# Four-direction selective scan layers over 64 by 64 images

A Trainium2 kernel in raw Bass, and a series of changes to it. Each change is traced through the code, then its result is given.

For each layer and image the kernel scans 192 channels in four directions, in chunks of 1024 positions with 24 scan units each. The Sync engine loads the rank rows, inputs and B and C rows of the next chunk while the current one runs. The Tensor engine forms the step sizes in `z`, spreads them over units and gathers outputs in `quad`; the Scalar engine takes exponentials and the pieces of the softplus; the Vector engine scans; Pool multiplies by C and finishes the softplus. The tiles of step sizes and of their products with the inputs are split into `hi` and `lo` parts for the Tensor engine. Every engine has its own instruction stream, and counted semaphores such as `lo_ok`, `du_ok` and `z_pe` order them.

## The inputs

The reference program's inputs, by name, type and shape:

~~~text
x: float32 [8, 64, 64, 96]
L0_conv_in_proj_w: float32 [384, 96]
L0_conv_conv_w: float32 [192, 1, 3, 3]
L0_conv_conv_b: float32 [192]
L0_conv_x_proj_w: float32 [152, 192]
L0_conv_dt_projs_w: float32 [768, 6]
L0_conv_A_logs: float32 [768, 16]
L0_conv_Ds: float32 [768]
L0_conv_dt_projs_bias: float32 [768]
L0_conv_norm_w: float32 [192]
L0_conv_norm_b: float32 [192]
L0_conv_out_proj_w: float32 [96, 192]
L1_conv_in_proj_w: float32 [384, 96]
L1_conv_conv_w: float32 [192, 1, 3, 3]
L1_conv_conv_b: float32 [192]
L1_conv_x_proj_weight: float32 [4, 38, 192]
L1_conv_dt_projs_weight: float32 [4, 192, 6]
L1_conv_dt_projs_bias: float32 [4, 192]
L1_conv_A_logs: float32 [768, 16]
L1_conv_Ds: float32 [768]
L1_conv_direction_Bs: float32 [4, 16]
L1_conv_pf_w1: float32 [32, 2]
L1_conv_pf_b1: float32 [32]
L1_conv_pf_w2: float32 [4, 32]
L1_conv_pf_b2: float32 [4]
L1_conv_ln_g: float32 [192]
L1_conv_ln_b: float32 [192]
L1_conv_out_proj_w: float32 [96, 192]
L2_conv_in_proj_w: float32 [384, 96]
L2_conv_conv_w: float32 [192, 1, 3, 3]
L2_conv_conv_b: float32 [192]
L2_conv_x_proj_weight: float32 [4, 38, 192]
L2_conv_dt_projs_weight: float32 [4, 192, 6]
L2_conv_dt_projs_bias: float32 [4, 192]
L2_conv_A_logs: float32 [768, 16]
L2_conv_Ds: float32 [768]
L2_conv_ln_gamma: float32 [192]
L2_conv_ln_beta: float32 [192]
L2_conv_out_proj_w: float32 [96, 192]
L3_conv_in_proj_w: float32 [384, 96]
L3_conv_conv_w: float32 [192, 1, 3, 3]
L3_conv_conv_b: float32 [192]
L3_conv_x_proj_weight: float32 [4, 38, 192]
L3_conv_dt_projs_weight: float32 [4, 192, 6]
L3_conv_dt_projs_bias: float32 [4, 192]
L3_conv_A_logs: float32 [768, 16]
L3_conv_Ds: float32 [768]
L3_conv_ln_gamma: float32 [192]
L3_conv_ln_beta: float32 [192]
L3_conv_out_proj_w: float32 [96, 192]
~~~

## The kernel

This version passes the check below. Parts that the changes do not touch are left out, as marked.

~~~python
from contextlib import ExitStack
import numpy as np
import concourse.bass as bass
from concourse import mybir
ALU = mybir.AluOpType
ACT = mybir.ActivationFunctionType
AX_X = mybir.AxisListType.X
F32 = mybir.dt.float32
F32R = mybir.dt.float32r
U32 = mybir.dt.uint32
P = 128
HH = WW = 64
L = HH * WW
DM = 96
DI = 192
DB = DI - P
K = 4
N = 16
R = 6
XD = R + 2 * N
G8 = P // N
UN = DI // G8
UA = P // G8
CH = 1024
NC = L // CH
SL = 512
NS = L // SL
BLK = L // P
RDA = 4
RH = 8
LEAD = 5
CREDIT = 32
PADW = WW + 2
LAYERS = [
    dict(name="L0_conv", xproj="x_proj_w", dtw="dt_projs_w", g="norm_w", b="norm_b", eps=1e-6, dirs=["n", "w", "rn", "rw"]),
    dict(name="L1_conv", xproj="x_proj_weight", dtw="dt_projs_weight", g="ln_g", b="ln_b", eps=1e-5, dirs=["g"] * 4),
    dict(name="L2_conv", xproj="x_proj_weight", dtw="dt_projs_weight", g="ln_gamma", b="ln_beta", eps=1e-5, dirs=["n", "w", "rn", "rw"]),
    dict(name="L3_conv", xproj="x_proj_weight", dtw="dt_projs_weight", g="ln_gamma", b="ln_beta", eps=1e-5, dirs=["n", "rn", "w", "rw"]),
]
def unit_place(t):
    if t < UA:
        return True, t % 4, t // 4
    return False, (t - UA) % 2, (t - UA) // 2
def by_columns(ap):
    return ap.rearrange("p (h w) -> p w h", w=WW)
def span(i, n):
    return slice(i * n, (i + 1) * n) if isinstance(i, int) else bass.ds(i * n, n)
def by_order(spec):
    d = spec["dirs"]
    return list(range(K)) if d[0] == "g" else [d.index(kind) for kind in ("n", "rn", "w", "rw")]
def build(nc, B, layers, t_in, out):
    ctx = ExitStack()
    with ctx:
        def sb(name, shape, dt=F32):
            return ctx.enter_context(nc.sbuf_tensor(name, shape, dt))
        def sem(name):
            return ctx.enter_context(nc.semaphore(name))
        def dram(name, shape):
            return nc.dram_tensor(name, shape, F32, kind="Internal").ap()
        stream = [dram(f"stream{i}", [B, DM, L]) for i in range(len(layers) - 1)]
        xs_d = dram("xs_by_direction", [K, DI, L])
        xd_d = dram("xproj_by_direction", [K, XD, L])
        xr_d = dram("xproj_reversed", [K, XD, L])
        y_d = dram("y_by_direction", [K, DI, L])
# ... lines 65 to 70 left out
        w_dt = sb("w_dt", [P, K * DI])
        rank = sb("rank", [P, CH])[:]
        a_neg = sb("a_neg", [P, K * UN])
        y_sum = sb("y_sumA", [P, L])[:], sb("y_sumB", [P, L])[:]
        vecA = sb("channel_vectorsA", [P, 16])
        vecB = sb("channel_vectorsB", [DB, 16])
        V_D, V_DTB, V_CB, V_G, V_B, V_DS = 0, 4, 8, 9, 10, 13
# ... lines 78 to 91 left out
        SHARED = 36 * CH
        with nc.sbuf_tensor("split_parts", [P, 12 * CH], F32R) as parts:
# ... lines 94 to 96 left out
        def place(n, start=None):
            if start is not None:
                at[0] = start
            a = arena[:, at[0]:at[0] + n]
            at[0] += n
            return a
# ... lines 103 to 144 left out
        ps = ctx.enter_context(nc.psum_tensor("banks", [P, 8, 512], F32))
        def bank(i, rows=P, cols=512, row0=0):
            return ps[row0:row0 + rows, i, 0:cols]
        ps_dt = ps[:, 0:2, :].rearrange("p a b -> p (a b)")
# ... lines 149 to 151 left out
            def __init__(self, c, m, k):
                self.c, self.m, self.k = (c, m, k) if not isinstance(c, int) else (None, 0, c * m + k)
            def __add__(self, n):
                return Count(self.c, self.m, self.k + n) if self.c is not None else Count(0, 0, self.k + n)
            def __sub__(self, n):
                return self + -n
            def __mul__(self, n):
                return Count(self.c, self.m * n, self.k * n) if self.c is not None else Count(0, 0, self.k * n)
        class Signal:
            def __init__(self, name, per, credit=CREDIT):
                self.h, self.per, self.credit = sem(name), per, credit
            def at(self, gb, n):
                b, g0 = gb
                n = n if isinstance(n, Count) else Count(0, 0, n)
                v = g0 * self.per + n.k + self.credit
                assert v >= 0
                if n.c is not None:
                    v = n.c * n.m + v
                return v if isinstance(b, int) else b * self.per + v
        CHK = K * NC
        CONV_ENDS = [4 * (i // 3) + (1, 2, 4)[i % 3] for i in range(3 * NS // 2)]
# ... lines 173 to 260 left out
        ready = [sum(2 + K if q else 4 for q in is_tab[:i + 1]) for i in range(len(layers))]
        def reverse(kind):
            return "r" in kind
        def stored(kind):
            return int("w" in kind)
        def place_of(c, kind):
            return c * -1 + (NC - 1) if reverse(kind) else c
        def x_tiles(tab, k):
            return (xs_one, xs_two)[k % 2 if tab else 0]
        def ln_eps(li, rows=P):
            return vecA[0:rows, 11:12] if layers[li]["eps"] == 1e-6 else vecA[0:rows, 12:13]
        def per_layer():
            for i, spec in enumerate(layers):
                yield i, spec, i * B, spec["dirs"][0] == "g"
        def loaded(eng, li, b, c, k):
            s, one = (ld_mix, (2 + 2 * K) * 16) if mixed[li] else (ld_all, 64)
            alike = sum(q == mixed[li] for q in mixed[:li])
            eng.wait_ge(s[k % 2].h, s[k % 2].at((b, alike * B), Count(c, 2 * one, (k // 2 + 1) * one)))
        def nxt(c, k):
            return (c, k + 1) if k < K - 1 else (c + 1, 0)
        def chunks(eng, body):
            with eng.Fori(0, NC - 1) as c:
                for k in range(K):
                    body(c, k, False)
            for k in range(K):
                body(NC - 1, k, k == K - 1)
        def uno(c, k, t):
            return Count(c, K * UN, k * UN + t)
        def cno(c, k):
            return Count(c, K, k)
        def passed(eng):
            eng.sem_inc(step_done[eng], 1)
        def credit(eng, *signals):
            for s in signals:
                eng.sem_inc(s.h, CREDIT)
        @block.sync
        def _(sp):
# ... lines 298 to 301 left out
            for li, spec, g0, tab in per_layer():
# ... lines 303 to 316 left out
                for j, k in enumerate(by_order(spec)):
                    for dst, rows in ((w_xpA, slice(0, P)), (w_xpB, slice(P, DI))):
                        loads.append((dst[:, j * XD:(j + 1) * XD], t_in[nm + spec["xproj"]][rows, k * XD:(k + 1) * XD]))
                if tab:
                    loads += [(dir_b[R:R + N, :], t_in[nm + "direction_Bs"]),
# ... lines 322 to 328 left out
                with sp.Fori(0, B) as b:
                    gb, tb, nb = (b, g0), (b, 0), (b, g0 - B * sum(is_tab[:li]))
                    sp.dma_start(x_in[0:DM, :], src_x[b]).then_inc(x_ld.h, 16)
                    if tab:
# ... lines 333 to 335 left out
                        for k in range(K):
# ... lines 337 to 340 left out
                            sp.wait_ge(xp_dve.h, xp_dve.at(gb, (k + 1) * NS))
                            sp.dma_start(xd_d[k], xdt_tab[k % 2][0:XD, :]).then_inc(tab_st[k % 2].h, 16)
                        stores = [(q, tb, 96) for q in tab_st]
                    else:
# ... lines 345 to 347 left out
                        for o in range(2):
# ... lines 349 to 353 left out
                            sp.wait_ge(xp_dve.h, xp_dve.at(gb, 2 * (o + 1) * NS))
                            for j, k in enumerate(by_order(spec)[2 * o:2 * o + 2]):
                                sp.dma_start(xd_d[k], xdt[o][j * XD:(j + 1) * XD, :]).then_inc(pre_st[o].h, 16)
                                if mixed[li]:
                                    sp.dma_start(xr_d[k], xdr[o][j * XD:(j + 1) * XD, :]).then_inc(xr_st.h, 16)
                        stores = [(q, nb, 64) for q in pre_st] + ([(xr_st, tb, 64)] if mixed[li] else [])
                    for q, base, n in stores:
                        sp.wait_ge(q.h, q.at(base, n))
                        passed(sp)
                    ld = ld_mix if mixed[li] else ld_all
                    def load(c, k):
                        par = k % 2
                        sp.wait_ge(z_pe.h, z_pe.at(gb, cno(c, k) * 2))
                        passed(sp)
                        sp.wait_ge(ev.h, ev.at(gb, (cno(c, k) - 1) * 2))
                        passed(sp)
                        sp.wait_ge(pr.h, pr.at(gb, (cno(c, k) - 1) * UN))
                        passed(sp)
                        sp.wait_ge(du_ok.h, du_ok.at(gb, cno(c, k) * 2))
                        passed(sp)
                        kind = spec["dirs"][k]
                        cols = span(place_of(c, kind), CH)
                        src, (xA, xB) = k if tab else stored(kind), x_tiles(tab, k)
                        sp.dma_start(rank[0:R, :], xd_d[k, 0:R, cols]).then_inc(ld_r.h, 16)
                        sp.dma_start(xA, xs_d[src, 0:P, cols]).then_inc(ld[par].h, 16)
                        sp.dma_start(xB[0:DB, :], xs_d[src, P:DI, cols]).then_inc(ld[par].h, 16)
                        for dst, row in ((bt[par], R), (ct[par], R + N)):
                            if mixed[li]:
                                for m in range(K):
                                    alike = reverse(spec["dirs"][m]) == reverse(kind)
                                    src = (xd_d if alike else xr_d)[m, row:row + N, cols].unsqueeze(1).broadcast_to([N, G8 // K, CH])
                                    sp.dma_start(dst[m:P:K, :], src).then_inc(ld[par].h, 16)
                            else:
                                src = xd_d[k, row:row + N, cols].unsqueeze(1).broadcast_to([N, G8, CH])
                                sp.dma_start(dst, src).then_inc(ld[par].h, 16)
                    def body(c, k, last):
                        if not last:
                            load(*nxt(c, k))
                        if last:
                            sp.wait_ge(lo_ok.h, lo_ok.at(gb, CHK * 3))
                            passed(sp)
                            sp.dma_start(x_all[0:DM, :], src_x[b]).then_inc(x_again.h, 16)
                        if not tab:
                            return
                        cols = span(c, CH)
                        sp.wait_ge(ev.h, ev.at(gb, cno(c, k) * 2 + 1))
                        passed(sp)
                        sp.dma_start(y_d[k, 0:P, cols], yoA).then_inc(stA.h, 16)
                        sp.wait_ge(ev.h, ev.at(gb, cno(c, k) * 2 + 2))
                        passed(sp)
                        sp.dma_start(y_d[k, P:DI, cols], yoB[0:DB, :]).then_inc(stB.h, 16)
                    load(0, 0)
                    chunks(sp, body)
# ... lines 407 to 430 left out
        def _(pe):
# ... lines 432 to 434 left out
            for li, spec, g0, tab in per_layer():
# ... lines 436 to 449 left out
                with pe.Fori(0, B) as b:
# ... lines 451 to 456 left out
                    def conv(i, outs):
                        if i >= 4:
                            pe.wait_ge(cv_act.h, cv_act.at(gb, CONV_ENDS[i - 4]))
                        for tap in range(9):
                            dy, dx = divmod(tap, 3)
                            for p0, m, d0, s in outs:
                                mm = pe.matmul(bank(i % 4, m, SL, p0), w_conv[:, tap * DI + d0:tap * DI + d0 + m],
                                               xn_img[:, s * rows + dy:s * rows + dy + rows, dx:dx + WW],
                                               start=tap == 0, stop=tap == 8)
                        mm.then_inc(cv_pe.h, 1)
                    def xproj(o, s, A, B):
                        i = o * NS + s
                        if i >= 4:
                            pe.wait_ge(xp_dve.h, xp_dve.at(gb, 2 * (i - 3)))
                        out_rows, w = bank(4 + i % 4, 2 * XD), slice(2 * o * XD, 2 * (o + 1) * XD)
                        pe.matmul(out_rows, w_xpA[:, w], A, start=True, stop=False)
                        pe.matmul(out_rows, w_xpB[:, w], B, start=False, stop=True).then_inc(xp_pe.h, 2)
                    def xproj_rows(pair):
                        pe.wait_ge(cv_act.h, cv_act.at(gb, CONV_ENDS[3 * pair + 2]))
                        for s in (2 * pair, 2 * pair + 1):
                            cols = slice(s * SL, (s + 1) * SL)
                            xproj(0, s, xcA[:, cols], xcB[0:DB, cols])
# ... lines 479 to 501 left out
                    for k in range(K if tab else 0):
# ... lines 503 to 505 left out
                        for m in range(NS):
                            i = k * NS + m
                            if m >= 2:
                                pe.wait_ge(pm_cpA.h, pm_cpA.at(tb, i - 1))
                                pe.wait_ge(pm_cpB.h, pm_cpB.at(tb, i - 1))
                            elif k:
                                pe.wait_ge(pm_dve.h, pm_dve.at(gb, k))
                                pe.wait_ge(pm_act.h, pm_act.at(gb, k))
# ... lines 514 to 535 left out
                    def z(c, k, half, spread_so_far):
                        if half == 0:
                            pe.wait_ge(ld_r.h, ld_r.at(gb, (cno(c, k) + 1) * 16))
                        d0, m = (0, P) if half == 0 else (P, DB)
                        pe.wait_ge(ex.h, ex.at(gb, spread_so_far))
                        for h in range(2):
                            mm = pe.matmul(ps_dt[0:m, h * SL:(h + 1) * SL], w_dt[:, k * DI + d0:k * DI + d0 + m],
                                           rank[:, h * SL:(h + 1) * SL], start=True, stop=True)
                        mm.then_inc(z_pe.h, 1)
                    z_at = (6, 12)
                    def spread_rows(dst, tile, par, group, part):
                        for h in range(2):
                            for j, src in enumerate((hi[tile][par], lo[tile][par])):
                                v = (group * 4 + part) * P
                                mm = pe.matmul(dst[:, h * SL:(h + 1) * SL], spread_r[:, v:v + P],
                                               src[:, h * SL:(h + 1) * SL], start=j == 0, stop=j == 1)
                        return mm
                    def unit(c, k, t, z_before=None):
                        first, rg, part = unit_place(t)
                        u = uno(c, k, t)
                        if t == 0:
                            pe.wait_ge(lo_ok.h, lo_ok.at(gb, cno(c, k) * 3 + 2))
                        if t == UA:
                            pe.wait_ge(lo_ok.h, lo_ok.at(gb, cno(c, k) * 3 + 3))
                        for what in ("dt", "du") if z_before is None else ("du", "dt"):
                            if what == "dt":
                                pe.wait_ge(ex.h, ex.at(gb, u))
                                if z_before is not None:
                                    pe.wait_ge(z_act.h, z_act.at(gb, z_before))
                                spread_rows(ps_dt, "dtA" if first else "mixB", k % 2, rg, part).then_inc(dt_f.h, 1)
                            else:
                                pe.wait_ge(sc.h, sc.at(gb, u - 1))
                                spread_rows(ps_du[t % 2], "duA" if first else "mixB", k % 2,
                                            rg if first else 2 + rg, part).then_inc(du_f.h, 1)
                    def quad(c, k, m):
                        pe.wait_ge(pr.h, pr.at(gb, uno(c, k, 4 * m + 4)))
                        if m == 0:
                            pe.wait_ge(ev.h, ev.at(gb, cno(c, k) * 2))
                        if m == 4:
                            pe.wait_ge(ev.h, ev.at(gb, cno(c, k) * 2 + 1))
                        for h in range(2):
                            for t in range(4 * m, 4 * m + 4):
                                _, rg, part = unit_place(t)
                                mm = pe.matmul(ps_y[32 * rg:32 * rg + 32, h * SL:(h + 1) * SL],
                                               gather8[:, part * 32:(part + 1) * 32],
                                               state[t % RH][:, h * SL:(h + 1) * SL], start=part == 0, stop=part == 3)
                        mm.then_inc(yq.h, 1)
                    def body(c, k, last):
                        for t in range(LEAD, UN if last else UN + LEAD):
                            if t < UN:
                                z_before = None
                                if not last and t - 1 in z_at:
                                    z_before = cno(*nxt(c, k)) * 2 + z_at.index(t - 1) + 1
                                unit(c, k, t, z_before)
                            else:
                                unit(*nxt(c, k), t - UN)
                            if not last and t in z_at:
                                z(*nxt(c, k), z_at.index(t), uno(c, k, t + 1))
                            if t >= 7 and t % 4 == 3:
                                quad(c, k, t // 4 - 1)
                        if last:
                            quad(c, k, 5)
                    for half in range(2):
                        z(0, 0, half, 0)
                        pe.wait_ge(z_act.h, z_act.at(gb, half + 1))
                    for t in range(LEAD):
                        unit(0, 0, t)
                    chunks(pe, body)
                    if tab:
                        for i in range(K * BLK // 2):
                            k, m = divmod(i, BLK // 2)
# ... lines 607 to 673 left out
        def _(act):
            credit(act, gn_act, cv_act, pm_act, pm_cpB, ys0, ex, ca, z_act, sp_a, sp_e, sp_w, sp_l, hi_ok,
                   zz_act, sq_act, ln_act, rs_act, af, yt_act)
            for li, spec, g0, tab in per_layer():
# ... lines 678 to 688 left out
                with act.Fori(0, B) as b:
# ... lines 690 to 723 left out
                    def decays(c, k, t):
                        u = uno(c, k, t)
                        act.wait_ge(dt_f.h, dt_f.at(gb, u + 1))
                        act.wait_ge(sc.h, sc.at(gb, u - RDA + 1))
                        act.activation(decay[(t) % RDA], ps_dt, ACT.Exp,
                                       scale=a_neg[:, k * UN + t:k * UN + t + 1]).then_inc(ex.h, 1)
                    def keep(c, k, t):
                        act.wait_ge(sc.h, sc.at(gb, uno(c, k, t) + 1))
                        end = 0 if reverse(spec["dirs"][k]) else CH - 1
                        act.activation(carry[:, k * UN + t:k * UN + t + 1], state[t % RH][:, end:end + 1],
                                       ACT.Copy).then_inc(ca.h, 1)
                    def soft(c, k, half, step):
                        m, vec = (P, vecA) if half == 0 else (DB, vecB)
                        n = cno(c, k) * 2 + half
                        bias = vec[:, V_DTB + k:V_DTB + k + 1]
                        if step == 0:
                            act.wait_ge(z_pe.h, z_pe.at(gb, n + 1))
                            act.wait_ge(sp_r.h, sp_r.at(gb, n))
                            act.wait_ge(sp_l.h, sp_l.at(gb, n))
                            act.activation(wz[0:m, :], ps_dt[0:m, :], ACT.Identity, bias=bias).then_inc(z_act.h, 1)
                        elif step == 1:
                            act.wait_ge(z_act.h, z_act.at(gb, n + 1))
                            act.wait_ge(lo_ok.h, lo_ok.at(gb, cno(c, k) * 3))
                            act.activation(rz[half][0:m, :], wz[0:m, :], ACT.Relu)
                            act.activation(az[half][0:m, :], wz[0:m, :], ACT.Abs).then_inc(sp_a.h, 1)
                        elif step == 2:
                            act.wait_ge(sp_a.h, sp_a.at(gb, n + 1))
                            act.activation(az[half][0:m, :], az[half][0:m, :], ACT.Exp, scale=-1.0).then_inc(sp_e.h, 1)
                        elif step == 3:
                            act.wait_ge(sp_e.h, sp_e.at(gb, n + 1))
                            act.activation(wz[0:m, :], az[half][0:m, :], ACT.Identity, bias=1.0).then_inc(sp_w.h, 1)
                        else:
                            act.wait_ge(sp_w.h, sp_w.at(gb, n + 1))
                            act.wait_ge(dt_ok.h, dt_ok.at(gb, n))
                            act.activation(lz[0:m, :], wz[0:m, :], ACT.Ln).then_inc(sp_l.h, 1)
                    def split(c, k, i):
                        s = (dt_ok, du_ok, du_ok)[i]
                        act.wait_ge(s.h, s.at(gb, cno(c, k) * 2 + (1, 1, 2)[i]))
                        act.activation(hi[("dtA", "duA", "mixB")[i]][k % 2], (rz[0], az[0], rz[1])[i], ACT.Copy).then_inc(hi_ok.h, 1)
                    steps = {6: (soft, 0, 0), 7: (soft, 0, 1), 8: (soft, 0, 2), 9: (soft, 0, 3), 10: (soft, 0, 4),
                             12: (soft, 1, 0), 13: (soft, 1, 1), 14: (soft, 1, 2), 15: (soft, 1, 3), 19: (soft, 1, 4),
                             20: (split, 0), 21: (split, 1), 26: (split, 2)}
                    def body(c, k, last):
                        for t in range(LEAD, UN + (2 if last else LEAD)):
                            if t < UN:
                                decays(c, k, t)
                            elif not last:
                                decays(*nxt(c, k), t - UN)
                            if t - 2 < UN:
                                keep(c, k, t - 2)
                            else:
                                keep(*nxt(c, k), t - 2 - UN)
                            if not last and t in steps:
                                fn, *args = steps[t]
                                fn(*nxt(c, k), *args)
                    act.wait_ge(xp_dve.h, xp_dve.at(gb, K * NS))
                    for q, base, n in ([(q, tb, 96) for q in tab_st] if tab else
                                       [(q, nb, 64) for q in pre_st] + ([(xr_st, tb, 64)] if mixed[li] else [])):
                        act.wait_ge(q.h, q.at(base, n))
                    for half in range(2):
                        for step in range(5):
                            soft(0, 0, half, step)
                        for i in ((0, 1), (2,))[half]:
                            split(0, 0, i)
                    for t in range(LEAD):
                        decays(0, 0, t)
                        if t >= 2:
                            keep(0, 0, t - 2)
                    chunks(act, body)
                    if tab:
                        for i in range(K * BLK // 2):
                            k, m = divmod(i, BLK // 2)
                            if m == 0 and k >= 2:
                                act.wait_ge(ys_st[k % 2].h, ys_st[k % 2].at(tb, k // 2 * BLK * 16))
                            act.wait_ge(yt_pe.h, yt_pe.at(tb, i + 1))
# ... lines 799 to 812 left out
                    for s in range(NS + 2):
                        if s < NS:
                            act.wait_ge(yc.h, yc.at(gb, s + 1))
                            if s >= 2:
                                act.wait_ge(va_pe.h, va_pe.at(gb, s - 1))
                            cols = slice(s * SL, (s + 1) * SL)
                            act.activation(sq[s % 2][:, 0:SL], y_sum[0][:, cols], ACT.Square)
                            act.activation(sq[s % 2][0:DB, SL:2 * SL], y_sum[1][0:DB, cols], ACT.Square).then_inc(sq_act.h, 1)
                        v = s - 1
                        if 0 <= v < NS:
# ... lines 823 to 829 left out
                        if 0 <= a < NS:
                            act.wait_ge(yn.h, yn.at(gb, a + 1))
                            cols = slice(a * SL, (a + 1) * SL)
                            for m, yy, vec in ((P, y_sum[0], vecA), (DB, y_sum[1], vecB)):
                                ins = act.activation(yy[0:m, cols], yy[0:m, cols], ACT.Identity,
                                                     scale=vec[:, V_G:V_G + 1], bias=vec[:, V_B:V_B + 1])
                            ins.then_inc(af.h, 1)
        @block.vector
        def _(dve):
# ... lines 839 to 848 left out
            for li, spec, g0, tab in per_layer():
# ... lines 850 to 876 left out
                with dve.Fori(0, B) as b:
# ... lines 878 to 931 left out
                    def unit(c, k, t):
                        u = uno(c, k, t)
                        if t == 0:
                            loaded(dve, li, b, c, k)
                        dve.wait_ge(du_f.h, du_f.at(gb, u + 1))
                        dve.tensor_tensor(ps_du[t % 2], ps_du[t % 2], bt[k % 2], ALU.mult).then_inc(dbu.h, 1)
                        dve.wait_ge(ex.h, ex.at(gb, u + 1))
                        dve.wait_ge(yq.h, yq.at(gb, cno(c, k) * 6 + (t // 4 - 1)))
                        dve.wait_ge(dbu.h, dbu.at(gb, u + 1))
                        col = k * UN + t
                        way = slice(None, None, -1 if reverse(spec["dirs"][k]) else 1)
                        dve.tensor_tensor_scan(state[t % RH][:, way], decay[t % RDA][:, way], ps_du[t % 2][:, way], carry[:, col:col + 1],
                                               ALU.mult, ALU.add).then_inc(sc.h, 1)
                    def out_y(c, k, half):
                        n, m, kind = cno(c, k), (P, DB)[half], spec["dirs"][k]
                        dve.wait_ge(yq.h, yq.at(gb, n * 6 + (4 if half == 0 else 6)))
                        if tab:
                            st, o, vec = ((stA, yoA, vecA), (stB, yoB, vecB))[half]
                            dve.wait_ge(st.h, st.at(tb, n * 16))
                            dve.scalar_tensor_tensor(o[0:m, :], x_tiles(tab, k)[half][0:m, :], vec[:, V_D + k:V_D + k + 1],
                                                     ps_y[0:m, :], ALU.mult, ALU.add).then_inc(ev.h, 1)
                        else:
                            dve.wait_ge(ys0.h, ys0.at(nb, 2))
                            dve.wait_ge(ev.h, ev.at(gb, n * 2))
                            lines = span(place_of(c, kind), CH // WW)
                            image = y_sum[half][0:m, :].rearrange("p (h w) -> p h w" if stored(kind) == 0 else "p (h w) -> p w h", w=WW)
                            dve.tensor_tensor(image[:, lines, :], image[:, lines, :],
                                              ps_y[0:m, :].rearrange("p (a b) -> p a b", b=WW), ALU.add).then_inc(ev.h, 1)
                    def rest(c, k, half):
                        n, m = cno(c, k) * 2 + half, (P, DB)[half]
                        dve.wait_ge(sp_w.h, sp_w.at(gb, n + 1))
                        dve.scalar_tensor_tensor(az[half][0:m, :], wz[0:m, :], -1.0, az[half][0:m, :], ALU.add, ALU.subtract).then_inc(sp_r.h, 1)
                    def du_b(c, k):
                        dve.wait_ge(dt_ok.h, dt_ok.at(gb, cno(c, k) * 2 + 2))
                        loaded(dve, li, b, c, k)
                        dve.tensor_tensor(rz[1][DB:P, :], rz[1][0:DB, :], x_tiles(tab, k)[1][0:DB, :], ALU.mult).then_inc(du_ok.h, 1)
                    def norm_again(dst):
                        dve.wait_ge(x_again.h, x_again.at(gb, 16))
                        dve.wait_ge(du_f.h, du_f.at(gb, (CHK - 1) * UN))
                        dve.tensor_scalar(dst[0:DM, :], x_all[0:DM, :], gn_v[:, 4:5], gn_v[:, 7:8],
                                          ALU.subtract, ALU.mult).then_inc(xg_ok.h, 1)
                    def body(c, k, last):
                        for t in range(LEAD, UN if last else UN + LEAD):
                            if t < UN:
                                unit(c, k, t)
                            else:
                                unit(*nxt(c, k), t - UN)
                            if not last:
                                if t == 8:
                                    rest(*nxt(c, k), 0)
                                if t == 14:
                                    rest(*nxt(c, k), 1)
                                if t == 23:
                                    du_b(*nxt(c, k))
                            if t == 22:
                                out_y(c, k, 0)
                            if last and t == 16 and not tab:
                                norm_again(xg)
                        out_y(c, k, 1)
                    rest(0, 0, 0)
                    rest(0, 0, 1)
                    du_b(0, 0)
                    for t in range(LEAD):
                        unit(0, 0, t)
                    chunks(dve, body)
                    if tab:
                        dve.wait_ge(yr_ld.h, yr_ld.at(tb, K * 16))
                        norm_again(xg_tab)
                        dve.tensor_tensor(ytok[0], ytok[0], ytok[1], ALU.add).then_inc(yr_ad.h, 1)
                        dve.tensor_tensor(ytok[2], ytok[2], ytok[3], ALU.add).then_inc(yr_ad.h, 1)
                        dve.wait_ge(yr_ad.h, yr_ad.at(tb, 2))
# ... lines 1003 to 1010 left out
                    for s in range(NS + 4):
                        if s < NS:
                            dve.wait_ge(mu_pe.h, mu_pe.at(gb, s + 1))
                            cols = slice(s * SL, (s + 1) * SL)
                            for m, yy in ((P, y_sum[0]), (DB, y_sum[1])):
                                ins = dve.tensor_tensor(yy[0:m, cols], yy[0:m, cols], bank(6 + s % 2, m), ALU.subtract)
                            ins.then_inc(yc.h, 1)
                        v = s - 2
                        if 0 <= v < NS:
                            dve.wait_ge(rs_act.h, rs_act.at(gb, v + 1))
                            cols = slice(v * SL, (v + 1) * SL)
                            for m, yy in ((P, y_sum[0]), (DB, y_sum[1])):
                                ins = dve.tensor_tensor(yy[0:m, cols], yy[0:m, cols], rs[v % 3][0:m, :], ALU.mult)
                            ins.then_inc(yn.h, 1)
                        o = s - 4
# ... lines 1026 to 1030 left out
        def _(pool):
            credit(pool, xz, pr, sp_s, dt_ok, du_ok, lo_ok, gt)
            pool.wait_ge(const_in, 96)
            for li, spec, g0, tab in per_layer():
                pool.wait_ge(wts_ok, ready[li])
                with pool.Fori(0, B) as b:
# ... lines 1037 to 1052 left out
                    def unit(c, k, t):
                        pool.wait_ge(ca.h, ca.at(gb, uno(c, k, t) + 1))
                        pool.tensor_tensor(state[t % RH], state[t % RH], ct[k % 2], ALU.mult).then_inc(pr.h, 1)
                    def soft(c, k, half, step):
                        m, n = (P, DB)[half], cno(c, k) * 2 + half
                        if step == 0:
                            pool.wait_ge(sp_r.h, sp_r.at(gb, n + 1))
                            pool.tensor_tensor(rz[half][0:m, :], rz[half][0:m, :], az[half][0:m, :], ALU.subtract).then_inc(sp_s.h, 1)
                        elif step == 1:
                            pool.wait_ge(sp_l.h, sp_l.at(gb, n + 1))
                            pool.wait_ge(sp_s.h, sp_s.at(gb, n + 1))
                            pool.tensor_tensor(rz[half][0:m, :], rz[half][0:m, :], lz[0:m, :], ALU.add).then_inc(dt_ok.h, 1)
                        else:
                            pool.wait_ge(dt_ok.h, dt_ok.at(gb, n + 1))
                            loaded(pool, li, b, c, k)
                            pool.tensor_tensor(az[half][0:m, :], rz[half][0:m, :], x_tiles(tab, k)[0], ALU.mult).then_inc(du_ok.h, 1)
                    def split(c, k, i):
                        tile = ("dtA", "duA", "mixB")[i]
                        pool.wait_ge(hi_ok.h, hi_ok.at(gb, cno(c, k) * 3 + i + 1))
                        pool.tensor_tensor(lo[tile][k % 2], (rz[0], az[0], rz[1])[i], hi[tile][k % 2].bitcast(F32),
                                           ALU.subtract).then_inc(lo_ok.h, 1)
                    steps = {8: (soft, 0, 0), 10: (soft, 0, 1), 12: (soft, 0, 2), 14: (soft, 1, 0), 18: (soft, 1, 1),
                             19: (split, 0), 20: (split, 1), 24: (split, 2)}
                    def body(c, k, last):
                        for t in range(LEAD, UN if last else UN + LEAD):
                            if t < UN:
                                unit(c, k, t)
                            else:
                                unit(*nxt(c, k), t - UN)
                            if not last and t in steps:
                                fn, *args = steps[t]
                                fn(*nxt(c, k), *args)
                    for fn, *args in ((soft, 0, 0), (soft, 0, 1), (soft, 0, 2), (split, 0), (split, 1),
                                      (soft, 1, 0), (soft, 1, 1), (split, 2)):
                        fn(0, 0, *args)
                    for t in range(LEAD):
                        unit(0, 0, t)
                    chunks(pool, body)
                    if tab:
                        for k in range(K):
                            pool.wait_ge(yt_act.h, yt_act.at(tb, (k + 1) * BLK // 2))
                            passed(pool)
                            for blk in range(BLK):
# ... lines 1096 to 1100 left out
                    for s in range(NS):
                        pool.wait_ge(af.h, af.at(gb, s + 1))
                        pool.wait_ge(zz_act.h, zz_act.at(gb, 2 * NS))
                        cols = slice(s * SL, (s + 1) * SL)
                        for m, yy, zz in ((P, y_sum[0], zsA), (DB, y_sum[1], zsB)):
                            ins = pool.tensor_tensor(yy[0:m, cols], yy[0:m, cols], zz[0:m, cols], ALU.mult)
                        ins.then_inc(gt.h, 1)
def scan_orders():
# ... lines 1109 to 1169 left out
def kernel(**inputs):
# ... lines 1171 to 1174 left out
    for name, a in {**{n: laid_out(n, v) for n, v in inputs.items()}, **constants()}.items():
        arrays["in_" + name] = a
        t_in[name] = nc.dram_tensor("in_" + name, a.shape, mybir.dt.from_np(a.dtype), kind="ExternalInput").ap()
    B = arrays["in_x"].shape[0]
    out = nc.dram_tensor("out_x", [B, DM, L], F32, kind="ExternalOutput").ap()
# ... lines 1180 to 1183 left out
~~~

## The check

Each version is built for the chip and then run in the instruction-level simulator with its race detector on. The run must end, and the outputs must be finite and agree with the reference within bounds. A version can fail by a data race (a PSUM bank conflict among them), a semaphore race, a deadlock, NaN or inf, wrong values, a read of memory that it has not written, or a refusal by the build. The simulator fills memory that was never written with NaN and refuses most reads of bytes that still belong to an earlier tile.

## Change 1, to the kernel above

~~~diff
--- before.py
+++ after.py
@@ -743,7 +743,7 @@
                             act.activation(wz[0:m, :], ps_dt[0:m, :], ACT.Identity, bias=bias).then_inc(z_act.h, 1)
                         elif step == 1:
                             act.wait_ge(z_act.h, z_act.at(gb, n + 1))
-                            act.wait_ge(lo_ok.h, lo_ok.at(gb, cno(c, k) * 3))
+                            act.wait_ge(lo_ok.h, lo_ok.at(gb, cno(c, k) * 3 + half - 1))
                             act.activation(rz[half][0:m, :], wz[0:m, :], ACT.Relu)
                             act.activation(az[half][0:m, :], wz[0:m, :], ACT.Abs).then_inc(sp_a.h, 1)
                         elif step == 2:
~~~

The change lowers the `lo_ok` count that the Scalar engine awaits before the `Relu` and `Abs` of `soft` by one for half 0 and leaves half 1's count as it was. Two things are to be checked: whether every earlier reader of `rz[0]` and `az[0]` has finished at the lower count, and whether the writes of `rz[1]` and `az[1]` still follow the `split` that reads `rz[1]`.

Let n be `cno(c, k)`. Pool's `split` raises `lo_ok` three times a chunk, for `split` 0, 1 and 2 in that order (steps 19, 20 and 24), so 3n - 1 stands for `split` 1 of chunk n - 1. The Trainium skill's "GPSIMD Engine Reference" has each core take instructions one after another and an instruction complete only when all eight cores have; that count therefore covers `split` 0 and Pool's earlier `soft` steps too. Pool's `split` also awaits `hi_ok` for its own index, so the Scalar copies of `rz[0]` and `az[0]` are finished. The one `split` not covered picks `rz[1]` from `(rz[0], az[0], rz[1])[i]`.

Half 1 gives 3n + 1 - 1 = 3n, which is `split` 2 of chunk n - 1. Its `hi_ok` wait covers the Scalar copy of `rz[1]`, and of the readers of `az[1]`, Pool's `soft` step 0 precedes it in Pool's order and itself awaits `rest` through `sp_r`. For n = 0 the value is 31 with `CREDIT`, so `assert v >= 0` holds. A lower count adds no wait.

Verdict: it passes the check.

Result: the version passed the check.

## Change 2, to the kernel above

This one passes the check and is taken as given; a later change starts from it.

~~~diff
--- before.py
+++ after.py
@@ -29,6 +29,13 @@
 RDA = 4
 RH = 8
 LEAD = 5
+Z_AT = (6, 12)
+ACT_STEPS = {6: [("soft", 0, 0)], 7: [("soft", 0, 1)], 8: [("soft", 0, 2)], 9: [("soft", 0, 3)], 10: [("soft", 0, 4)],
+             12: [("soft", 1, 0)], 13: [("soft", 1, 1)], 14: [("soft", 1, 2)], 15: [("soft", 1, 3)], 19: [("soft", 1, 4)],
+             20: [("split", 0)], 21: [("split", 1)], 26: [("split", 2)]}
+REST_AT, DU_B_AT, OUT_A_AT = (8, 14), 23, 22
+POOL_STEPS = {8: [("soft", 0, 0)], 10: [("soft", 0, 1)], 12: [("soft", 0, 2)], 14: [("soft", 1, 0)], 18: [("soft", 1, 1)],
+              19: [("split", 0)], 20: [("split", 1)], 24: [("split", 2)]}
 CREDIT = 32
 PADW = WW + 2
 LAYERS = [
@@ -542,7 +549,6 @@
                             mm = pe.matmul(ps_dt[0:m, h * SL:(h + 1) * SL], w_dt[:, k * DI + d0:k * DI + d0 + m],
                                            rank[:, h * SL:(h + 1) * SL], start=True, stop=True)
                         mm.then_inc(z_pe.h, 1)
-                    z_at = (6, 12)
                     def spread_rows(dst, tile, par, group, part):
                         for h in range(2):
                             for j, src in enumerate((hi[tile][par], lo[tile][par])):
@@ -584,13 +590,13 @@
                         for t in range(LEAD, UN if last else UN + LEAD):
                             if t < UN:
                                 z_before = None
-                                if not last and t - 1 in z_at:
-                                    z_before = cno(*nxt(c, k)) * 2 + z_at.index(t - 1) + 1
+                                if not last and t - 1 in Z_AT:
+                                    z_before = cno(*nxt(c, k)) * 2 + Z_AT.index(t - 1) + 1
                                 unit(c, k, t, z_before)
                             else:
                                 unit(*nxt(c, k), t - UN)
-                            if not last and t in z_at:
-                                z(*nxt(c, k), z_at.index(t), uno(c, k, t + 1))
+                            if not last and t in Z_AT:
+                                z(*nxt(c, k), Z_AT.index(t), uno(c, k, t + 1))
                             if t >= 7 and t % 4 == 3:
                                 quad(c, k, t // 4 - 1)
                         if last:
@@ -760,9 +766,6 @@
                         s = (dt_ok, du_ok, du_ok)[i]
                         act.wait_ge(s.h, s.at(gb, cno(c, k) * 2 + (1, 1, 2)[i]))
                         act.activation(hi[("dtA", "duA", "mixB")[i]][k % 2], (rz[0], az[0], rz[1])[i], ACT.Copy).then_inc(hi_ok.h, 1)
-                    steps = {6: (soft, 0, 0), 7: (soft, 0, 1), 8: (soft, 0, 2), 9: (soft, 0, 3), 10: (soft, 0, 4),
-                             12: (soft, 1, 0), 13: (soft, 1, 1), 14: (soft, 1, 2), 15: (soft, 1, 3), 19: (soft, 1, 4),
-                             20: (split, 0), 21: (split, 1), 26: (split, 2)}
                     def body(c, k, last):
                         for t in range(LEAD, UN + (2 if last else LEAD)):
                             if t < UN:
@@ -773,9 +776,8 @@
                                 keep(c, k, t - 2)
                             else:
                                 keep(*nxt(c, k), t - 2 - UN)
-                            if not last and t in steps:
-                                fn, *args = steps[t]
-                                fn(*nxt(c, k), *args)
+                            for what, *args in () if last else ACT_STEPS.get(t, ()):
+                                (soft if what == "soft" else split)(*nxt(c, k), *args)
                     act.wait_ge(xp_dve.h, xp_dve.at(gb, K * NS))
                     for q, base, n in ([(q, tb, 96) for q in tab_st] if tab else
                                        [(q, nb, 64) for q in pre_st] + ([(xr_st, tb, 64)] if mixed[li] else [])):
@@ -977,13 +979,13 @@
                             else:
                                 unit(*nxt(c, k), t - UN)
                             if not last:
-                                if t == 8:
+                                if t == REST_AT[0]:
                                     rest(*nxt(c, k), 0)
-                                if t == 14:
+                                if t == REST_AT[1]:
                                     rest(*nxt(c, k), 1)
-                                if t == 23:
+                                if t == DU_B_AT:
                                     du_b(*nxt(c, k))
-                            if t == 22:
+                            if t == OUT_A_AT:
                                 out_y(c, k, 0)
                             if last and t == 16 and not tab:
                                 norm_again(xg)
@@ -1071,17 +1073,14 @@
                         pool.wait_ge(hi_ok.h, hi_ok.at(gb, cno(c, k) * 3 + i + 1))
                         pool.tensor_tensor(lo[tile][k % 2], (rz[0], az[0], rz[1])[i], hi[tile][k % 2].bitcast(F32),
                                            ALU.subtract).then_inc(lo_ok.h, 1)
-                    steps = {8: (soft, 0, 0), 10: (soft, 0, 1), 12: (soft, 0, 2), 14: (soft, 1, 0), 18: (soft, 1, 1),
-                             19: (split, 0), 20: (split, 1), 24: (split, 2)}
                     def body(c, k, last):
                         for t in range(LEAD, UN if last else UN + LEAD):
                             if t < UN:
                                 unit(c, k, t)
                             else:
                                 unit(*nxt(c, k), t - UN)
-                            if not last and t in steps:
-                                fn, *args = steps[t]
-                                fn(*nxt(c, k), *args)
+                            for what, *args in () if last else POOL_STEPS.get(t, ()):
+                                (soft if what == "soft" else split)(*nxt(c, k), *args)
                     for fn, *args in ((soft, 0, 0), (soft, 0, 1), (soft, 0, 2), (split, 0), (split, 1),
                                       (soft, 1, 0), (soft, 1, 1), (split, 2)):
                         fn(0, 0, *args)
~~~

## Change 3, on top of change 2

~~~diff
--- before.py
+++ after.py
@@ -29,13 +29,13 @@
 RDA = 4
 RH = 8
 LEAD = 5
-Z_AT = (6, 12)
-ACT_STEPS = {6: [("soft", 0, 0)], 7: [("soft", 0, 1)], 8: [("soft", 0, 2)], 9: [("soft", 0, 3)], 10: [("soft", 0, 4)],
-             12: [("soft", 1, 0)], 13: [("soft", 1, 1)], 14: [("soft", 1, 2)], 15: [("soft", 1, 3)], 19: [("soft", 1, 4)],
-             20: [("split", 0)], 21: [("split", 1)], 26: [("split", 2)]}
-REST_AT, DU_B_AT, OUT_A_AT = (8, 14), 23, 22
-POOL_STEPS = {8: [("soft", 0, 0)], 10: [("soft", 0, 1)], 12: [("soft", 0, 2)], 14: [("soft", 1, 0)], 18: [("soft", 1, 1)],
-              19: [("split", 0)], 20: [("split", 1)], 24: [("split", 2)]}
+Z_AT = (6, 16)
+ACT_STEPS = {6: [("soft", 0, 0)], 8: [("split", 2)], 9: [("soft", 0, 1)], 10: [("soft", 0, 2)], 11: [("soft", 0, 3)],
+             12: [("soft", 0, 4)], 16: [("soft", 1, 0)], 17: [("soft", 1, 1)], 18: [("soft", 1, 2)],
+             19: [("soft", 1, 3), ("split", 0)], 20: [("split", 1)], 21: [("soft", 1, 4)]}
+REST_AT, DU_B_AT, OUT_A_AT = (10, 21), 6, 22
+POOL_STEPS = {7: [("split", 2)], 10: [("soft", 0, 0)], 13: [("soft", 0, 1)], 15: [("soft", 0, 2)], 17: [("split", 0)],
+              19: [("split", 1)], 23: [("soft", 1, 0)], 26: [("soft", 1, 1)]}
 CREDIT = 32
 PADW = WW + 2
 LAYERS = [
@@ -597,9 +597,10 @@
                                 unit(*nxt(c, k), t - UN)
                             if not last and t in Z_AT:
                                 z(*nxt(c, k), Z_AT.index(t), uno(c, k, t + 1))
-                            if t >= 7 and t % 4 == 3:
-                                quad(c, k, t // 4 - 1)
+                            if t >= 8 and t % 4 == 0:
+                                quad(c, k, t // 4 - 2)
                         if last:
+                            quad(c, k, 4)
                             quad(c, k, 5)
                     for half in range(2):
                         z(0, 0, half, 0)
@@ -749,7 +750,7 @@
                             act.activation(wz[0:m, :], ps_dt[0:m, :], ACT.Identity, bias=bias).then_inc(z_act.h, 1)
                         elif step == 1:
                             act.wait_ge(z_act.h, z_act.at(gb, n + 1))
-                            act.wait_ge(lo_ok.h, lo_ok.at(gb, cno(c, k) * 3))
+                            act.wait_ge(lo_ok.h, lo_ok.at(gb, cno(c, k) * 3 + half - 1))
                             act.activation(rz[half][0:m, :], wz[0:m, :], ACT.Relu)
                             act.activation(az[half][0:m, :], wz[0:m, :], ACT.Abs).then_inc(sp_a.h, 1)
                         elif step == 2:
@@ -776,8 +777,11 @@
                                 keep(c, k, t - 2)
                             else:
                                 keep(*nxt(c, k), t - 2 - UN)
-                            for what, *args in () if last else ACT_STEPS.get(t, ()):
-                                (soft if what == "soft" else split)(*nxt(c, k), *args)
+                            for what, *args in ACT_STEPS.get(t, ()):
+                                if args == [2]:
+                                    split(c, k, 2)
+                                elif not last:
+                                    (soft if what == "soft" else split)(*nxt(c, k), *args)
                     act.wait_ge(xp_dve.h, xp_dve.at(gb, K * NS))
                     for q, base, n in ([(q, tb, 96) for q in tab_st] if tab else
                                        [(q, nb, 64) for q in pre_st] + ([(xr_st, tb, 64)] if mixed[li] else [])):
@@ -785,8 +789,9 @@
                     for half in range(2):
                         for step in range(5):
                             soft(0, 0, half, step)
-                        for i in ((0, 1), (2,))[half]:
-                            split(0, 0, i)
+                        if half == 0:
+                            split(0, 0, 0)
+                            split(0, 0, 1)
                     for t in range(LEAD):
                         decays(0, 0, t)
                         if t >= 2:
@@ -983,8 +988,8 @@
                                     rest(*nxt(c, k), 0)
                                 if t == REST_AT[1]:
                                     rest(*nxt(c, k), 1)
-                                if t == DU_B_AT:
-                                    du_b(*nxt(c, k))
+                            if t == DU_B_AT:
+                                du_b(c, k)
                             if t == OUT_A_AT:
                                 out_y(c, k, 0)
                             if last and t == 16 and not tab:
@@ -992,7 +997,6 @@
                         out_y(c, k, 1)
                     rest(0, 0, 0)
                     rest(0, 0, 1)
-                    du_b(0, 0)
                     for t in range(LEAD):
                         unit(0, 0, t)
                     chunks(dve, body)
@@ -1079,10 +1083,13 @@
                                 unit(c, k, t)
                             else:
                                 unit(*nxt(c, k), t - UN)
-                            for what, *args in () if last else POOL_STEPS.get(t, ()):
-                                (soft if what == "soft" else split)(*nxt(c, k), *args)
+                            for what, *args in POOL_STEPS.get(t, ()):
+                                if args == [2]:
+                                    split(c, k, 2)
+                                elif not last:
+                                    (soft if what == "soft" else split)(*nxt(c, k), *args)
                     for fn, *args in ((soft, 0, 0), (soft, 0, 1), (soft, 0, 2), (split, 0), (split, 1),
-                                      (soft, 1, 0), (soft, 1, 1), (split, 2)):
+                                      (soft, 1, 0), (soft, 1, 1)):
                         fn(0, 0, *args)
                     for t in range(LEAD):
                         unit(0, 0, t)
~~~

The change re-times the softplus and split steps, issues each `quad` later, and moves `du_b` and `split` 2 into the chunk that uses them. Two things are to be checked: whether each `lo_ok` and `du_ok` count still stands for the writes and reads its waiters need, and whether the new order in the engines' queues leaves no cycle of waits, the last chunk included.

Pool runs `split` 2 of chunk n at t = 7 of its own body and `split` 0 and 1 of n + 1 at 17 and 19, so `lo_ok` still rises through 3n + 1, 3n + 2, 3n + 3. Half 0 of n + 1 awaits 3n + 2, the end of the reads of `rz[0]` and `az[0]`; half 1 awaits 3n + 3, the end of `split` 2's read of `rz[1]`. `du_ok` reaches 2n + 2 only with `du_b` of n: Pool's next increment stands behind `split` 2.

Scalar's `split` 2 (t = 8) needs `du_b` (Vector t = 6), which needs `dt_ok` from the previous body. Pool's unit 7 needs `keep` 7, Scalar t = 9. `rest` at t = 10 needs Scalar t = 11, whose `keep` needs scan 9. `quad` m at 4m + 8 needs Pool's unit 4m + 3; Tensor unit t needs no scan later than t - 2. Unit 0 of n + 1 needs `split` 1, reached after `keep` 19 at Scalar t = 21. In the last body `split` 2 and `du_b` still run, and `quad` 4 and 5 follow the loop. None of these waits leads back to a step that stands behind it.

Verdict: it passes the check.

Result: the version passed the check.

## Change 4, on top of change 3

~~~diff
--- before.py
+++ after.py
@@ -372,16 +372,16 @@
                         par = k % 2
                         sp.wait_ge(z_pe.h, z_pe.at(gb, cno(c, k) * 2))
                         passed(sp)
+                        kind = spec["dirs"][k]
+                        cols = span(place_of(c, kind), CH)
+                        sp.dma_start(rank[0:R, :], xd_d[k, 0:R, cols]).then_inc(ld_r.h, 16)
                         sp.wait_ge(ev.h, ev.at(gb, (cno(c, k) - 1) * 2))
                         passed(sp)
                         sp.wait_ge(pr.h, pr.at(gb, (cno(c, k) - 1) * UN))
                         passed(sp)
                         sp.wait_ge(du_ok.h, du_ok.at(gb, cno(c, k) * 2))
                         passed(sp)
-                        kind = spec["dirs"][k]
-                        cols = span(place_of(c, kind), CH)
                         src, (xA, xB) = k if tab else stored(kind), x_tiles(tab, k)
-                        sp.dma_start(rank[0:R, :], xd_d[k, 0:R, cols]).then_inc(ld_r.h, 16)
                         sp.dma_start(xA, xs_d[src, 0:P, cols]).then_inc(ld[par].h, 16)
                         sp.dma_start(xB[0:DB, :], xs_d[src, P:DI, cols]).then_inc(ld[par].h, 16)
                         for dst, row in ((bt[par], R), (ct[par], R + N)):
@@ -750,7 +750,7 @@
                             act.activation(wz[0:m, :], ps_dt[0:m, :], ACT.Identity, bias=bias).then_inc(z_act.h, 1)
                         elif step == 1:
                             act.wait_ge(z_act.h, z_act.at(gb, n + 1))
-                            act.wait_ge(lo_ok.h, lo_ok.at(gb, cno(c, k) * 3 + half - 1))
+                            act.wait_ge(lo_ok.h, lo_ok.at(gb, cno(c, k) * 3))
                             act.activation(rz[half][0:m, :], wz[0:m, :], ACT.Relu)
                             act.activation(az[half][0:m, :], wz[0:m, :], ACT.Abs).then_inc(sp_a.h, 1)
                         elif step == 2:
~~~

The change issues the `rank` load right after the `z_pe` wait, ahead of three other waits, and has both halves of `soft` step 1 await the same `lo_ok` count. Two things are to be checked: whether `split` 2 of the current chunk can finish without anything the Scalar engine issues after that wait, and whether the `z_pe` wait alone covers every earlier read of `rank`.

In chunk n's body the Scalar engine reaches step 1 of half 0 for chunk n + 1 at t = 9 and now awaits 3n + 3, Pool's `split` 2 of chunk n at Pool's t = 7. Ahead of it Pool has unit 7, which needs `keep` 7; Scalar issues that at t = 9 too, but `body` calls `keep` before it looks into `ACT_STEPS`. `split` 2 also needs `hi_ok` from Scalar's t = 8, which needs `du_b` at Vector t = 6, which needs `dt_ok` from the previous body. `keep` 7 needs scan 7, fed by `decays` at Scalar t = 7. All of it lies ahead of the wait, so the wait ends.

`rank` is a tensor of its own, `sb("rank", [P, CH])[:]`, read as the moving operand in `z`. Each of the two `z` calls per chunk raises `z_pe` on its last matmul, and the Trainium skill's "TensorE: Matmul & The Clock Gate" has matmuls finish in program order. `cno(c, k) * 2` thus covers all earlier reads. The `ev`, `pr` and `du_ok` waits still precede the loads of the x, `bt` and `ct` tiles.

Verdict: it passes the check.

Result: the version passed the check.

## Change 5, on top of change 3

~~~diff
--- before.py
+++ after.py
@@ -372,16 +372,16 @@
                         par = k % 2
                         sp.wait_ge(z_pe.h, z_pe.at(gb, cno(c, k) * 2))
                         passed(sp)
+                        kind = spec["dirs"][k]
+                        cols = span(place_of(c, kind), CH)
+                        sp.dma_start(rank[0:R, :], xd_d[k, 0:R, cols]).then_inc(ld_r.h, 16)
                         sp.wait_ge(ev.h, ev.at(gb, (cno(c, k) - 1) * 2))
                         passed(sp)
                         sp.wait_ge(pr.h, pr.at(gb, (cno(c, k) - 1) * UN))
                         passed(sp)
                         sp.wait_ge(du_ok.h, du_ok.at(gb, cno(c, k) * 2))
                         passed(sp)
-                        kind = spec["dirs"][k]
-                        cols = span(place_of(c, kind), CH)
                         src, (xA, xB) = k if tab else stored(kind), x_tiles(tab, k)
-                        sp.dma_start(rank[0:R, :], xd_d[k, 0:R, cols]).then_inc(ld_r.h, 16)
                         sp.dma_start(xA, xs_d[src, 0:P, cols]).then_inc(ld[par].h, 16)
                         sp.dma_start(xB[0:DB, :], xs_d[src, P:DI, cols]).then_inc(ld[par].h, 16)
                         for dst, row in ((bt[par], R), (ct[par], R + N)):
@@ -549,6 +549,7 @@
                             mm = pe.matmul(ps_dt[0:m, h * SL:(h + 1) * SL], w_dt[:, k * DI + d0:k * DI + d0 + m],
                                            rank[:, h * SL:(h + 1) * SL], start=True, stop=True)
                         mm.then_inc(z_pe.h, 1)
+                    z_at = (6, 12)
                     def spread_rows(dst, tile, par, group, part):
                         for h in range(2):
                             for j, src in enumerate((hi[tile][par], lo[tile][par])):
~~~

The change issues the `rank` load right after the `z_pe` wait, ahead of the `ev`, `pr` and `du_ok` waits, and defines a local `z_at` on the Tensor engine. Two things are to be checked: whether the `z_pe` wait alone covers every earlier read of `rank`, and whether the steps at which `z` is issued agree with the `soft` steps in `ACT_STEPS`.

`z` reads `rank[:, h * SL:(h + 1) * SL]` for h = 0 and 1 and attaches `z_pe` to the second matmul; it is called twice per chunk. The Trainium skill's "TensorE: Matmul & The Clock Gate" states that matmuls finish in program order, so `z_pe` at `cno(c, k) * 2` means that all four reads of every earlier chunk are over. The three waits now passed later concern the x, `bt` and `ct` tiles, whose loads still follow them. The source `xd_d` is complete, because the waits over `stores` come before `load(0, 0)`, and `z` still awaits `ld_r` at `(cno(c, k) + 1) * 16`.

`body` tests `t in Z_AT` and indexes `Z_AT`, which is (6, 16); the new local `z_at` is a different name and does not shadow it. `ACT_STEPS` puts step 0 of half 0 at 6 and of half 1 at 16. Units 7 and 17 await the matching `z_act` before rewriting `ps_dt`. Half 1's step 0 also needs `rest` of half 0 (Vector t = 10) and its logarithm (Scalar t = 12), both before 16.

Verdict: it passes the check.

Result: the version passed the check.
